# Redistribution of the expert-weight split and the softmax normalisation between GpSimd and VectorE in a fused token-mixer and expert kernel

A Trainium2 kernel in raw Bass, reviewed for correctness before it was run.

## The reference

~~~python
import numpy as np
import jax
import jax.numpy as jnp
def _softmax(x, axis=-1):
    return jax.nn.softmax(x, axis=axis)
def _gelu(x):
    return jax.nn.gelu(x, approximate=True)
def _silu(x):
    return jax.nn.silu(x)
def _sigmoid(x):
    return jax.nn.sigmoid(x)
def _layernorm(x, axis=-1, eps=1e-05):
    m = jnp.mean(x, axis=axis, keepdims=True)
    v = jnp.var(x, axis=axis, keepdims=True)
    return (x - m) / jnp.sqrt(v + eps)
def _scatter_add(tgt, idx, src, axis=0):
    return tgt.at[idx].add(src)
def _segment_sum(src, seg, n):
    return jax.ops.segment_sum(src, seg, n)
kernel_name = 'mk_early_fusion_d1_tok_img256_r4_c775e1'
def setup_inputs(seed: int=0):
    np.random.seed(seed)
    _w = jnp.asarray
    def _rec_inputs():
        import jax
        import jax.numpy as jnp
        _rk = jax.random.key(seed)
        x = -0.000395706 + 0.999959 * jax.random.normal(jax.random.fold_in(_rk, 1), (16, 1, 96, 96), jnp.float32)
        txt = -0.00371421 + 0.449605 * jax.random.normal(jax.random.fold_in(_rk, 2), (16, 128, 64), jnp.float32)
        return (x, txt)
    x, txt = _rec_inputs()
    def _L0_tok_setup():
        import jax, jax.numpy as jnp
        import numpy as np
        from jax import lax
        EMBED_DIM = 64
        key = jax.random.key(seed)
        ks = jax.random.split(key, 11)
        B, H, W = (64, 224, 224)
        D = EMBED_DIM
        x = jax.random.normal(ks[0], (B, 1, H, W), dtype=jnp.float32)
        conv_w = jax.random.normal(ks[1], (4, 1, 2, 2), dtype=jnp.float32) * 0.5
        conv_b = jax.random.normal(ks[2], (4,), dtype=jnp.float32) * 0.1
        s = 1.0 / np.sqrt(D)
        wq = jax.random.normal(ks[3], (D, D), dtype=jnp.float32) * s
        bq = jax.random.normal(ks[4], (D,), dtype=jnp.float32) * 0.02
        wk = jax.random.normal(ks[5], (D, D), dtype=jnp.float32) * s
        bk = jax.random.normal(ks[6], (D,), dtype=jnp.float32) * 0.02
        wv = jax.random.normal(ks[7], (D, D), dtype=jnp.float32) * s
        bv = jax.random.normal(ks[8], (D,), dtype=jnp.float32) * 0.02
        wo = jax.random.normal(ks[9], (D, D), dtype=jnp.float32) * s
        bo = jax.random.normal(ks[10], (D,), dtype=jnp.float32) * 0.02
        return {'x': x, 'conv_w': conv_w, 'conv_b': conv_b, 'wq': wq, 'bq': bq, 'wk': wk, 'bk': bk, 'wv': wv, 'bv': bv, 'wo': wo, 'bo': bo}
    _L0_tok_all = _L0_tok_setup()
    _L0_tok_in = {k: v for k, v in _L0_tok_all.items() if k in ('conv_w', 'conv_b', 'wq', 'bq', 'wk', 'bk', 'wv', 'bv', 'wo', 'bo')}
    del _L0_tok_all
    def _L0_attn_setup():
        import jax, jax.numpy as jnp
        import numpy as np
        import math
        D = 64
        K = 32
        B = 2
        L = 512
        MAX_SEQ = 2048
        PI = math.pi
        def _content_stream(x, Wk1, bk1, Wk2, bk2, Wq1, bq1, Wq2, bq2, Wvc, bvc):
            Bc, Lc, Dc = x.shape
            key_phase = jnp.tanh(jnp.tanh(x @ Wk1 + bk1) @ Wk2 + bk2) * PI
            query_phase = jnp.tanh(jnp.tanh(x @ Wq1 + bq1) @ Wq2 + bq2) * PI
            value = x @ Wvc + bvc
            cos_k = jnp.cos(key_phase)[..., None]
            sin_k = jnp.sin(key_phase)[..., None]
            v_e = value[:, :, None, :]
            mem_real = jnp.cumsum(cos_k * v_e, axis=1)
            mem_imag = jnp.cumsum(sin_k * v_e, axis=1)
            cos_q = jnp.cos(query_phase)[..., None]
            sin_q = jnp.sin(query_phase)[..., None]
            retrieved = (mem_real * cos_q + mem_imag * sin_q).sum(axis=2)
            positions = jnp.arange(1, Lc + 1, dtype=jnp.float32)
            norm = jnp.sqrt(positions * K)[None, :, None]
            return retrieved / norm
        def _pos_stream(x, base_phases, Wvp, bvp):
            Bc, Lc, Dc = x.shape
            phases = base_phases[:Lc][None]
            value = x @ Wvp + bvp
            cos_p = jnp.cos(phases)
            sin_p = jnp.sin(phases)
            mem_real = jnp.cumsum(value * cos_p, axis=1)
            mem_imag = jnp.cumsum(value * sin_p, axis=1)
            retrieved = mem_real * cos_p + mem_imag * sin_p
            positions = jnp.arange(1, Lc + 1, dtype=jnp.float32)
            return retrieved / jnp.sqrt(positions)[None, :, None]
        key = jax.random.key(seed)
        ks = jax.random.split(key, 24)
        s = 0.02
        inp = {}
        inp['x'] = jax.random.normal(ks[0], (B, L, D), dtype=jnp.float32)
        inp['base_phases'] = jax.random.normal(ks[1], (MAX_SEQ, D), dtype=jnp.float32) * PI
        inp['Wk1'] = jax.random.normal(ks[2], (D, D), dtype=jnp.float32) * s
        inp['bk1'] = jnp.zeros((D,), jnp.float32)
        inp['Wk2'] = jax.random.normal(ks[3], (D, K), dtype=jnp.float32) * s
        inp['bk2'] = jnp.zeros((K,), jnp.float32)
        inp['Wq1'] = jax.random.normal(ks[4], (D, D), dtype=jnp.float32) * s
        inp['bq1'] = jnp.zeros((D,), jnp.float32)
        inp['Wq2'] = jax.random.normal(ks[5], (D, K), dtype=jnp.float32) * s
        inp['bq2'] = jnp.zeros((K,), jnp.float32)
        inp['Wvc'] = jax.random.normal(ks[6], (D, D), dtype=jnp.float32) * s
        inp['bvc'] = jnp.zeros((D,), jnp.float32)
        inp['Wvp'] = jax.random.normal(ks[7], (D, D), dtype=jnp.float32) * s
        inp['bvp'] = jnp.zeros((D,), jnp.float32)
        inp['Wg1'] = jax.random.normal(ks[8], (D, D // 4), dtype=jnp.float32) * s
        inp['bg1'] = jnp.zeros((D // 4,), jnp.float32)
        inp['Wg2'] = jax.random.normal(ks[9], (D // 4, 2), dtype=jnp.float32) * s
        inp['bg2'] = jnp.zeros((2,), jnp.float32)
        inp['ln_g'] = jnp.ones((D,), jnp.float32)
        inp['ln_b'] = jnp.zeros((D,), jnp.float32)
        inp['Wo'] = jax.random.normal(ks[10], (D, D), dtype=jnp.float32) * s
        inp['bo'] = jnp.zeros((D,), jnp.float32)
        return inp
    _L0_attn_all = _L0_attn_setup()
    _L0_attn_in = {k: v for k, v in _L0_attn_all.items() if k in ('base_phases', 'Wk1', 'bk1', 'Wk2', 'bk2', 'Wq1', 'bq1', 'Wq2', 'bq2', 'Wvc', 'bvc', 'Wvp', 'bvp', 'Wg1', 'bg1', 'Wg2', 'bg2', 'ln_g', 'ln_b', 'Wo', 'bo')}
    del _L0_attn_all
    def _L0_ffn_setup():
        import jax, jax.numpy as jnp
        import numpy as np
        TOP_K = 2
        key = jax.random.key(seed)
        ks = jax.random.split(key, 4)
        B, L, D, H, E = (8, 1024, 64, 256, 8)
        s = 0.02
        return {'x': jax.random.normal(ks[0], (B, L, D), jnp.float32), 'Wg': jax.random.normal(ks[1], (D, E), jnp.float32) * s, 'bg': jnp.zeros((E,), jnp.float32), 'W1': jax.random.normal(ks[2], (E, D, H), jnp.float32) * s, 'b1': jnp.zeros((E, H), jnp.float32), 'W2': jax.random.normal(ks[3], (E, H, D), jnp.float32) * s, 'b2': jnp.zeros((E, D), jnp.float32)}
    _L0_ffn_all = _L0_ffn_setup()
    _L0_ffn_in = {k: v for k, v in _L0_ffn_all.items() if k in ('Wg', 'bg', 'W1', 'b1', 'W2', 'b2')}
    del _L0_ffn_all
    return {'x': x, 'txt': txt, 'L0_tok_conv_w': _L0_tok_in['conv_w'], 'L0_tok_conv_b': _L0_tok_in['conv_b'], 'L0_tok_wq': _L0_tok_in['wq'], 'L0_tok_bq': _L0_tok_in['bq'], 'L0_tok_wk': _L0_tok_in['wk'], 'L0_tok_bk': _L0_tok_in['bk'], 'L0_tok_wv': _L0_tok_in['wv'], 'L0_tok_bv': _L0_tok_in['bv'], 'L0_tok_wo': _L0_tok_in['wo'], 'L0_tok_bo': _L0_tok_in['bo'], 'L0_attn_base_phases': _L0_attn_in['base_phases'], 'L0_attn_Wk1': _L0_attn_in['Wk1'], 'L0_attn_bk1': _L0_attn_in['bk1'], 'L0_attn_Wk2': _L0_attn_in['Wk2'], 'L0_attn_bk2': _L0_attn_in['bk2'], 'L0_attn_Wq1': _L0_attn_in['Wq1'], 'L0_attn_bq1': _L0_attn_in['bq1'], 'L0_attn_Wq2': _L0_attn_in['Wq2'], 'L0_attn_bq2': _L0_attn_in['bq2'], 'L0_attn_Wvc': _L0_attn_in['Wvc'], 'L0_attn_bvc': _L0_attn_in['bvc'], 'L0_attn_Wvp': _L0_attn_in['Wvp'], 'L0_attn_bvp': _L0_attn_in['bvp'], 'L0_attn_Wg1': _L0_attn_in['Wg1'], 'L0_attn_bg1': _L0_attn_in['bg1'], 'L0_attn_Wg2': _L0_attn_in['Wg2'], 'L0_attn_bg2': _L0_attn_in['bg2'], 'L0_attn_ln_g': _L0_attn_in['ln_g'], 'L0_attn_ln_b': _L0_attn_in['ln_b'], 'L0_attn_Wo': _L0_attn_in['Wo'], 'L0_attn_bo': _L0_attn_in['bo'], 'L0_ffn_Wg': _L0_ffn_in['Wg'], 'L0_ffn_bg': _L0_ffn_in['bg'], 'L0_ffn_W1': _L0_ffn_in['W1'], 'L0_ffn_b1': _L0_ffn_in['b1'], 'L0_ffn_W2': _L0_ffn_in['W2'], 'L0_ffn_b2': _L0_ffn_in['b2']}
def reference(x, txt, L0_tok_conv_w, L0_tok_conv_b, L0_tok_wq, L0_tok_bq, L0_tok_wk, L0_tok_bk, L0_tok_wv, L0_tok_bv, L0_tok_wo, L0_tok_bo, L0_attn_base_phases, L0_attn_Wk1, L0_attn_bk1, L0_attn_Wk2, L0_attn_bk2, L0_attn_Wq1, L0_attn_bq1, L0_attn_Wq2, L0_attn_bq2, L0_attn_Wvc, L0_attn_bvc, L0_attn_Wvp, L0_attn_bvp, L0_attn_Wg1, L0_attn_bg1, L0_attn_Wg2, L0_attn_bg2, L0_attn_ln_g, L0_attn_ln_b, L0_attn_Wo, L0_attn_bo, L0_ffn_Wg, L0_ffn_bg, L0_ffn_W1, L0_ffn_b1, L0_ffn_W2, L0_ffn_b2):
    import jax
    import jax.numpy as jnp
    def _L0_tok_ref(x, conv_w, conv_b, wq, bq, wk, bk, wv, bv, wo, bo):
        import jax, jax.numpy as jnp
        import numpy as np
        from jax import lax
        EMBED_DIM = 64
        B = x.shape[0]
        D = EMBED_DIM
        feat = lax.conv_general_dilated(x, conv_w, window_strides=(2, 2), padding='VALID', dimension_numbers=('NCHW', 'OIHW', 'NCHW'))
        feat = feat + conv_b[None, :, None, None]
        qfeat = feat.reshape(B, -1)
        seq_len = qfeat.shape[1] // D
        qfeat = qfeat.reshape(B, seq_len, D)
        Q = jnp.einsum('bsd,ed->bse', qfeat, wq) + bq
        K = jnp.einsum('bsd,ed->bse', qfeat, wk) + bk
        V = jnp.einsum('bsd,ed->bse', qfeat, wv) + bv
        scores = jax.nn.softmax(jnp.einsum('bse,bte->bst', Q, K) / jnp.sqrt(jnp.float32(D)), axis=-1)
        attn_out = jnp.einsum('bst,bte->bse', scores, V)
        out = jnp.einsum('bse,fe->bsf', attn_out, wo) + bo
        return out
    def _L0_attn_ref(x, base_phases, Wk1, bk1, Wk2, bk2, Wq1, bq1, Wq2, bq2, Wvc, bvc, Wvp, bvp, Wg1, bg1, Wg2, bg2, ln_g, ln_b, Wo, bo):
        import jax, jax.numpy as jnp
        import numpy as np
        import math
        D = 64
        K = 32
        B = 2
        L = 512
        MAX_SEQ = 2048
        PI = math.pi
        def _content_stream(x, Wk1, bk1, Wk2, bk2, Wq1, bq1, Wq2, bq2, Wvc, bvc):
            Bc, Lc, Dc = x.shape
            key_phase = jnp.tanh(jnp.tanh(x @ Wk1 + bk1) @ Wk2 + bk2) * PI
            query_phase = jnp.tanh(jnp.tanh(x @ Wq1 + bq1) @ Wq2 + bq2) * PI
            value = x @ Wvc + bvc
            cos_k = jnp.cos(key_phase)[..., None]
            sin_k = jnp.sin(key_phase)[..., None]
            v_e = value[:, :, None, :]
            mem_real = jnp.cumsum(cos_k * v_e, axis=1)
            mem_imag = jnp.cumsum(sin_k * v_e, axis=1)
            cos_q = jnp.cos(query_phase)[..., None]
            sin_q = jnp.sin(query_phase)[..., None]
            retrieved = (mem_real * cos_q + mem_imag * sin_q).sum(axis=2)
            positions = jnp.arange(1, Lc + 1, dtype=jnp.float32)
            norm = jnp.sqrt(positions * K)[None, :, None]
            return retrieved / norm
        def _pos_stream(x, base_phases, Wvp, bvp):
            Bc, Lc, Dc = x.shape
            phases = base_phases[:Lc][None]
            value = x @ Wvp + bvp
            cos_p = jnp.cos(phases)
            sin_p = jnp.sin(phases)
            mem_real = jnp.cumsum(value * cos_p, axis=1)
            mem_imag = jnp.cumsum(value * sin_p, axis=1)
            retrieved = mem_real * cos_p + mem_imag * sin_p
            positions = jnp.arange(1, Lc + 1, dtype=jnp.float32)
            return retrieved / jnp.sqrt(positions)[None, :, None]
        pos_retrieved = _pos_stream(x, base_phases, Wvp, bvp)
        content_retrieved = _content_stream(x, Wk1, bk1, Wk2, bk2, Wq1, bq1, Wq2, bq2, Wvc, bvc)
        gates = jax.nn.softmax(jax.nn.relu(x @ Wg1 + bg1) @ Wg2 + bg2, axis=-1)
        combined = gates[:, :, 0:1] * pos_retrieved + gates[:, :, 1:2] * content_retrieved
        mu = combined.mean(axis=-1, keepdims=True)
        var = ((combined - mu) ** 2).mean(axis=-1, keepdims=True)
        normed = (combined - mu) / jnp.sqrt(var + 1e-05) * ln_g + ln_b
        return x + normed @ Wo + bo
    def _L0_ffn_ref(x, Wg, bg, W1, b1, W2, b2):
        import jax, jax.numpy as jnp
        import numpy as np
        TOP_K = 2
        B, L, D = x.shape
        E = W1.shape[0]
        xf = x.reshape(-1, D)
        gate_logits = xf @ Wg + bg
        top_w, top_i = jax.lax.top_k(gate_logits, TOP_K)
        top_w = jax.nn.softmax(top_w, axis=-1)
        w_dense = jnp.sum(jax.nn.one_hot(top_i, E, dtype=xf.dtype) * top_w[..., None], axis=1)
        out = jnp.zeros_like(xf)
        for e in range(E):
            h = jax.nn.gelu(xf @ W1[e] + b1[e], approximate=False)
            out = out + w_dense[:, e:e + 1] * (h @ W2[e] + b2[e])
        return out.reshape(B, L, D)
    h = _L0_tok_ref(x, L0_tok_conv_w, L0_tok_conv_b, L0_tok_wq, L0_tok_bq, L0_tok_wk, L0_tok_bk, L0_tok_wv, L0_tok_bv, L0_tok_wo, L0_tok_bo)
    h = jnp.concatenate([h, txt], axis=1)
    h = h + _L0_attn_ref(_layernorm(h, axis=-1), L0_attn_base_phases, L0_attn_Wk1, L0_attn_bk1, L0_attn_Wk2, L0_attn_bk2, L0_attn_Wq1, L0_attn_bq1, L0_attn_Wq2, L0_attn_bq2, L0_attn_Wvc, L0_attn_bvc, L0_attn_Wvp, L0_attn_bvp, L0_attn_Wg1, L0_attn_bg1, L0_attn_Wg2, L0_attn_bg2, L0_attn_ln_g, L0_attn_ln_b, L0_attn_Wo, L0_attn_bo)
    h = h + _L0_ffn_ref(_layernorm(h, axis=-1), L0_ffn_Wg, L0_ffn_bg, L0_ffn_W1, L0_ffn_b1, L0_ffn_W2, L0_ffn_b2)
    return h
_drawn_inputs = setup_inputs
def setup_inputs(seed=0):
    import zlib
    import numpy as np
    out = dict(_drawn_inputs(seed))
    spreads = {'L0_attn_bk1': (0.0, 0.8),
     'L0_attn_bk2': (0.0, 0.8),
     'L0_attn_bq1': (0.0, 0.8),
     'L0_attn_bq2': (0.0, 0.8),
     'L0_attn_bvc': (0.0, 0.1),
     'L0_attn_bvp': (0.0, 0.8),
     'L0_attn_bg1': (0.0, 0.8),
     'L0_attn_bg2': (0.0, 0.8),
     'L0_attn_ln_g': (1.0, 0.6),
     'L0_attn_ln_b': (0.0, 0.605),
     'L0_attn_bo': (0.0, 0.1),
     'L0_ffn_bg': (0.0, 0.1),
     'L0_ffn_b1': (0.0, 0.8),
     'L0_ffn_b2': (0.0, 0.1)}
    factors = {'L0_tok_bq': 4.559,
     'L0_tok_bk': 8.0,
     'L0_attn_base_phases': 8.0,
     'L0_attn_Wk1': 8.0,
     'L0_attn_Wk2': 8.0,
     'L0_attn_Wq1': 8.0,
     'L0_attn_Wq2': 8.0,
     'L0_attn_Wvp': 8.0,
     'L0_attn_Wg1': 8.0,
     'L0_attn_Wg2': 8.0,
     'L0_ffn_W1': 4.505,
     'L0_ffn_W2': 3.767}
    for name, (base, spread) in spreads.items():
        noise = np.random.default_rng([zlib.crc32(name.encode()), seed]).standard_normal(out[name].shape)
        drawn = base * np.exp(spread * noise) if base else spread * noise
        out[name] = jnp.asarray(drawn.astype(out[name].dtype))
    for name, factor in factors.items():
        out[name] = (out[name] * factor).astype(out[name].dtype)
    return out
~~~

## The kernel before

This version passed the check below.

Parts that the change does not touch are left out, as marked.

~~~python
from contextlib import ExitStack
import numpy as np
import concourse.bass as bass
from concourse import mybir
F32 = mybir.dt.float32
F32R = mybir.dt.float32r
ACT = mybir.ActivationFunctionType
ALU = mybir.AluOpType
AX = mybir.AxisListType
B, IMG, D, TXT = 16, 96, 64, 128
CH = 4
PATCH = (IMG // 2) ** 2 // D
SI = CH * PATCH
SC = SI // 2
L = SI + TXT
NP = B // 2
COLS = NP * L
NWIN = COLS // 128
GW = [min(4, NWIN - g) for g in range(0, NWIN, 4)]
NG = len(GW)
E, HID = 8, 256
MCH = [(m, min(128, L - m)) for m in range(0, L, 128)]
MOFF = [0, L, 2 * L - 128]
MEND = MOFF[2] + L - 256
EPS = 1e-5
WARM_UP = 10
LAST_PAIR = [min(512 * g + 128 * GW[g] - 1, COLS - 1) // L for g in range(NG)]
LAST_GROUP = [(L * b + L - 1) // 512 for b in range(NP)]
TWO_PI_1 = 6.28125
TWO_PI_2 = float(np.float32(np.round((2 * np.pi - TWO_PI_1) * 2 ** 22) / 2 ** 22))
TWO_PI_3 = float(np.float32(2 * np.pi - TWO_PI_1 - TWO_PI_2))
ROUND = 1.5 * 2.0 ** 23
PI32 = 3.1415925
COL = {}
for _name, _n in [("conv_w", 16), ("conv_b", 4), ("bq", 1), ("bk", 1), ("bv", 1), ("bo", 1),
                  ("kq1", 1), ("k2", 1), ("q2", 1), ("vp", 1), ("ln_g", 1), ("ln_b", 1), ("b1", 16),
                  ("sign", 1), ("sin_scale", 1), ("sin_bias", 1), ("half_pi", 1)]:
    COL[_name] = (sum(n for _, n in COL.values()), _n)
NCOL = sum(n for _, n in COL.values())
ROW = {}
for _name, _n in [("bvc", 64), ("bo", 64), ("bg1", 16), ("wg2", 32), ("bg2", 2), ("bg", 8), ("rank", 8)]:
    ROW[_name] = (sum(n for _, n in ROW.values()), _n)
NROW = sum(n for _, n in ROW.values())
SPL = {}
for _name, _n in [("kq1", 128), ("vc", 64), ("vp", 256), ("g1", 16), ("gate", 8)]:
    SPL[_name] = (sum(n for _, n in SPL.values()), _n)
NSPL = sum(n for _, n in SPL.values())
def make_plan():
    slots = {}
    def put(slot, order, stage, i):
        slots.setdefault(slot, []).append((order, stage, i))
    for b in range(NP):
        put(b, 0, "qkv", b)
        put(b + 1, 1, "scores", b)
        put(b + 1, 4.7, "exps", b)
        put(b + 2, 0.5, "probs_n", b)
        put(b + 2, 4.8, "w1_split", b)
        put(b + 2, 4.5, "probs_t", b)
        put(b + 3, 3, "mix", b)
        put(b + 4, 4, "tok_out", b)
    for g in range(NG):
        s = LAST_PAIR[g] + 5
        put(s, 5, "h0_t", g)
        put(s + 1, 1.2, "ln1_stats", g)
        put(s + 1, 7.2, "ln1_norm", g)
        put(s + 2, 6, "xn_t", g)
        put(s + 3, 7, "mix_gate", g)
        put(s + 2, 6.5, "residual", g)
        put(s + 4, 0.2, "gate_z", g)
        put(s + 4, 7.6, "gate_t", g)
        put(s + 5, 7.6, "gate_p", g)
    s3 = NP + 1
    for b in range(NP):
        put(s3 + b, 8, "hidden", b)
        put(s3 + b + 1, 7.5, "phases", b)
        put(s3 + b + 2, 0.4, "phase_abs", b)
        put(s3 + b + 2, 8.5, "content", b)
        put(s3 + b + 3, 0.5, "content_b", b)
    s4 = s3 + NP + 1
    for b in range(NP):
        put(s4 + b - 3, 8.6, "values", b)
        put(s4 + b - 2, 0.6, "streams", b)
        put(s4 if b < 2 else s4 + b - 2, 1 if b < 2 else 20, "trig", b)
        put(s4 + b, 8, "memory", b)
        put(s4 + b + 2, 1 if b == 0 else 7.5, "recall", b)
    s5 = s4 + NP + 2
    for g in range(NG):
        for e in range(E):
            put(s5 + E * g + e, 10, "expert", E * g + e)
            put(s5 + E * g + e + 1, 9, "wide", E * g + e)
            put(s5 + E * g + e + 1, 10.5, "expert_out", E * g + e)
        put(s5 + E * g + E + 1, 10.7, "finish", g)
    chain = ("combine", "ln2_stats", "ln2_norm", "norm_s", "attn_out", "ln3_stats", "ln3_norm", "xn2_t",
             "route", "route_t", "weights_t", "route_bias")
    first = ((0, 8.1), (0, 8.2), (1, 9), (3, 0.7), (3, 8.5), (3, 8.6), (5, 0.7), (6, 0.7),
             (6, 9), (7, 10.2), (8, 8.5), (8, 10.2))
    later = ((0, 10.2), (0, 12), (1, 11.1), (2, 10.2), (3, 10.2), (4, 0.2), (5, 11.4), (6, 10.2),
# ... lines 98 to 103 left out
PLAN = make_plan()
def fusion_block(nc, x_a, x_b, cols_d, tokw_d, phase_d, rows_d, attw_d, spl_d, txt_d, const_d, w1_d,
                 w2_d, b2_d, sel_d, out):
    with ExitStack() as ctx:
        def sb(name, shape, dt=F32):
            return ctx.enter_context(nc.sbuf_tensor(name, shape, dt))
        def sem(name):
            return ctx.enter_context(nc.semaphore(name))
# ... lines 112 to 119 left out
        spl_l = sb("spl_l", [128, NSPL], F32R)
        w1_h = sb("w1_h", [128, E * HID], F32R)
        w1_l = sb("w1_l", [128, E * HID], F32R)
        w2 = sb("w2", [128, 16, 64])
        b2_raw = sb("b2_raw", [32, 128])
# ... lines 125 to 140 left out
        featf = flat[:, 1152:2304].rearrange("p (b s) -> p b s", b=NP)
        w1_raw = sb("w1_raw", [128, E * HID])
        early = sb("early", [128, 3 * NP * SI])
        qs = early[:, 0:NP * SI].rearrange("p (b s) -> p b s", b=NP)
        ks = early[:, NP * SI:].rearrange("p (h b s) -> p h b s", h=2, b=NP)
        y = early[:, 0:4 * L].rearrange("p (n k t) -> p n k t", n=2, k=2)
        cum = early[:, 4 * L:8 * L].rearrange("p (n k t) -> p n k t", n=2, k=2)
        keyz = early[:, 8 * L:12 * L].rearrange("p (n h t) -> p n h t", n=2, h=2)
        vs = sb("vs", [128, 4, 256])
        early_p = sb("early_p", [128, 16 * SI])
        probs = early_p[:, 0:8 * SI].rearrange("p (n k s) -> p n k s", n=2, k=4)
        probs_t = early_p[:, 8 * SI:].rearrange("p (n h s) -> p n h s", n=2, h=2)
        mem = early_p[:, 0:4 * MEND].rearrange("p (n h s) -> p n h s", n=2, h=2)
        negmax = sb("negmax", [128, 2, 4])
        rsum = sb("rsum", [128, 2, 4])
        rinv = sb("rinv", [128, 2, 4])
        mixed = sb("mixed", [128, 2, SI])
        h0s = sb("h0s", [128, NP, L])
        h0f = h0s[:, :, :].rearrange("p b l -> p (b l)")
# ... lines 160 to 196 left out
        scaled = vs[:, :, :].rearrange("p (n a) c -> p n (a c)", n=2)
        acc = w1_raw[:, 0:1024].rearrange("p (n c) -> p n c", n=2)
        wide = w1_raw[:, 1024:2048].rearrange("p (n c) -> p n c", n=2)
        sel_raw = comb[0:32, :, :].rearrange("p n c -> p (n c)").rearrange("p (e c) -> p e c", e=E)
        ps = ctx.enter_context(nc.psum_tensor("ps", [128, 8, 512], F32))
        ld = {n: sem("ld_" + n) for n in ("pixa", "pixb", "cols", "tokw", "phase", "rows", "attw", "spl",
                                          "txt", "ident", "mask", "w1", "w2", "b2", "sel")}
        S = {n: sem(n) for n in (
            "conv", "qk_mm", "v_mm", "qk_sb", "v_sb", "score_mm", "rowmax", "exps", "rowinv", "pnorm",
            "pt_mm", "pt_v", "pt_a", "mix_mm", "mix_sb", "tok_mm", "h0_sb", "high0",
            "ht_mm", "h0t", "xt_mm", "xhl_sb", "mg_mm", "mg_z", "mg_t", "mg_p", "res_bo", "res_1",
            "split", "w1split", "hid_mm", "hid_sb", "vp_mm", "vp_used", "vc_mm", "vc_sb", "vc_b", "ph_mm", "ph_sb",
            "ph_abs", "trig_sb", "cum_sb", "pos_sb", "reduced", "base_abs", "base_trig", "base_n", "consts",
            "mem_mm", "mem_sb", "rec_mm", "rec_sb", "comb_mm", "comb_sb", "ns_mm", "ns_sb",
# ... lines 211 to 219 left out
        def row(name):
            a, n = ROW[name]
            return rows[:, a:a + n]
        def split(part, name):
            a, n = SPL[name]
            return part[:, a:a + n]
        def blocks(ap, width=64):
            return ap.rearrange("p (k d) -> p k d", d=width)
        def spread(ap, n, width=64):
            return ap.unsqueeze(2).to_broadcast([128, n, width])
        def over(ap, n):
            return ap.unsqueeze(1).to_broadcast([128, n, ap.shape[-1]])
        def nb(g):
            return 2 * GW[g]
        def cut(g):
            return slice(512 * g, 512 * g + 128 * GW[g])
        def xt_steps(g):
            return [range(w, min(w + 2, GW[g])) for w in range(0, GW[g], 2)]
        XT_DONE = [sum(len(xt_steps(k)) for k in range(g + 1)) for g in range(NG)]
        NXT = XT_DONE[-1]
        BLK_BEFORE = [sum(nb(k) for k in range(g)) for g in range(NG)]
        block = ctx.enter_context(nc.Block())
        @block.sync
        def _(sp):
            sp.dma_start(pix[:, 0, :, :], x_a).then_inc(ld["pixa"], 16)
            sp.dma_start(tokw[:, :], tokw_d).then_inc(ld["tokw"], 16)
            sp.dma_start(pix[:, 1, :, :], x_b).then_inc(ld["pixb"], 16)
            sp.dma_start(h0s[:, :, SI:L], txt_d).then_inc(ld["txt"], 16)
            sp.dma_start(spl_raw[:, :], spl_d).then_inc(ld["spl"], 16)
            sp.dma_start(attw[:, :], attw_d).then_inc(ld["attw"], 16)
            sp.dma_start(mask[:, :], const_d[:, 128:]).then_inc(ld["mask"], 16)
            sp.dma_start(w1_raw[:, :], w1_d).then_inc(ld["w1"], 16)
            sp.dma_start(w2[:, :, :], w2_d).then_inc(ld["w2"], 16)
            sp.dma_start(b2_raw[:, :], b2_d).then_inc(ld["b2"], 16)
            sp.dma_start(sel_raw, sel_d).then_inc(ld["sel"], 16)
            for g in range(NG):
                sp.wait_ge(S["out_sb"], g + 1)
                for h in range(2):
                    dst = out[COLS * h + 512 * g:COLS * h + 512 * g + 128 * GW[g], :]
                    src = res[:, cut(g)].rearrange("p (w h d) -> p w h d", h=2, d=64)[:, :, h, :]
                    sp.dma_start(dst.rearrange("(w p) d -> p w d", p=128), src).then_inc(S["stored"], 16)
            sp.wait_ge(S["stored"], 16 * 2 * NG)
        @block.gpsimd
        def _(pool):
            steps = [0]
            def link(ins):
                steps[0] += 1
                ins.then_inc(S["pchain"], 1)
                pool.wait_ge(S["pchain"], steps[0])
            pool.memset(ones[:, :], 1.0).then_inc(S["consts"], 1)
            link(pool.memset(minus_half[:, :], -0.5))
            link(pool.memset(ks[64:128, 0, :, :], 0.0))
            pool.memset(ks[0:64, 1, :, :], 0.0).then_inc(S["zeros"], 1)
            pool.wait_ge(S["zeros"], 1)
            pool.wait_ge(S["base_trig"], 1)
            pool.tensor_tensor(cos_n[:, :], cos_p[:, :], phase[:, 1, :], ALU.mult)
            pool.tensor_tensor(sin_n[:, :], sin_p[:, :], phase[:, 1, :], ALU.mult).then_inc(S["base_n"], 1)
            pool.wait_ge(S["base_n"], 1)
            def root(kind, g):
                pool.wait_ge(var_ok[kind], g + 1)
                pool.tensor_tensor(rstd[:, g % 2, 0:nb(g)], vare[:, g % 2, 0:nb(g)],
                                   minus_half[:, 0:nb(g)], ALU.pow).then_inc(rstd_ok[kind], 1)
            tail = MCH[2][1]
            for stage, i in PLAN:
                if stage == "probs_n":
                    pool.wait_ge(S["rowinv"], i + 1)
                    pool.tensor_tensor(probs[0:SC, i % 2, :, :], probs[0:SC, i % 2, :, :],
                                       rinv[0:SC, i % 2, :].unsqueeze(2).to_broadcast([SC, 4, SI]), ALU.mult)\
                        .then_inc(S["pnorm"], 1)
                elif stage == "ln1_stats":
                    root(0, i)
                elif stage == "ln1_norm":
                    pool.wait_ge(S["high0"], i + 1)
                    x = blocks(xn[:, i % 2, 0:128 * GW[i]])
                    n = nb(i)
                    pool.tensor_tensor(hl[:, i % 2, 0:n, 1, :], x, hl[:, i % 2, 0:n, 0, :], ALU.subtract)\
                        .then_inc(hl_ok[0], 1)
                elif stage == "residual":
                    pool.wait_ge(ld["rows"], 16)
                    pool.tensor_tensor(blocks(res[:, cut(i)]), blocks(res[:, cut(i)]),
                                       over(row("bo"), nb(i)), ALU.add).then_inc(S["res_bo"], 1)
                    pool.wait_ge(S["res_bo"], i + 1)
                    pool.tensor_tensor(res[:, cut(i)], res[:, cut(i)], xn[:, i % 2, 0:128 * GW[i]],
                                       ALU.add).then_inc(S["res_1"], 1)
                elif stage == "content_b":
                    pool.wait_ge(S["vc_sb"], i + 1)
                    pool.tensor_tensor(blocks(vc[:, i, 0:256]), blocks(vc[:, i, 0:256]), over(row("bvc"), 4), ALU.add)
                    pool.tensor_tensor(blocks(vc[0:tail, i, 256:384]), blocks(vc[0:tail, i, 256:384]),
                                       row("bvc")[0:tail, :].unsqueeze(1).to_broadcast([tail, 2, 64]), ALU.add)\
                        .then_inc(S["vc_b"], 1)
                elif stage == "streams":
                    if i == 0:
                        pool.wait_ge(S["score_mm"], NP)
                        pool.memset(keyz[:, :, :, :], 0.0).then_inc(S["key_zeros"], 1)
                    pool.wait_ge(S["cum_sb"], i + 1)
                    link(pool.tensor_tensor(cum[:, i % 2, 0, :], cum[:, i % 2, 0, :], cos_n[:, :], ALU.mult))
                    link(pool.tensor_tensor(cum[:, i % 2, 1, :], cum[:, i % 2, 1, :], sin_n[:, :], ALU.mult))
                    pool.tensor_tensor(h0s[:, i, :], cum[:, i % 2, 0, :], cum[:, i % 2, 1, :],
                                       ALU.add).then_inc(S["pos_sb"], 1)
# ... lines 319 to 331 left out
        def _(act):
# ... lines 333 to 350 left out
            for stage, i in PLAN:
                if stage == "qkv":
                    act.wait_ge(S["v_mm"], i + 1)
                    if i >= 4:
                        act.wait_ge(S["mix_mm"], i - 3)
                    act.activation(vs[0:SC, i % 4, :], ps[0:SC, 1, 0:256], ACT.Copy).then_inc(S["v_sb"], 1)
                elif stage == "exps":
                    act.wait_ge(S["rowmax"], i + 1)
                    for k in range(4):
                        ins = act.activation(probs[0:SC, i % 2, k, :],
                                             ps[0:SC, 2 + 2 * (i % 2) + k // 2, SI * (k % 2):SI * (k % 2) + SI],
                                             ACT.Exp, bias=negmax[0:SC, i % 2, k:k + 1],
                                             accum_out=rsum[0:SC, i % 2, k:k + 1])
                    ins.then_inc(S["exps"], 1)
                elif stage == "probs_t":
                    act.wait_ge(S["pt_mm"], i + 1)
                    act.activation(probs_t[0:SC, i % 2, 1, :], ps[0:SC, 3 + 2 * (i % 2), 0:2 * SI], ACT.Copy)\
                        .then_inc(S["pt_a"], 1)
                elif stage == "mix":
                    act.wait_ge(S["mix_mm"], i + 1)
                    act.activation(mixed[:, i % 2, :], ps[:, 1, 0:SI], ACT.Identity, bias=col("bv"))\
                        .then_inc(S["mix_sb"], 1)
                elif stage == "tok_out":
                    act.wait_ge(S["tok_mm"], i + 1)
                    act.activation(h0s[:, i, 0:SI], ps[:, 0, 0:SI], ACT.Identity, bias=col("bo"))\
                        .then_inc(S["h0_sb"], 1)
                elif stage == "h0_t":
# ... lines 378 to 409 left out
                elif stage == "trig":
# ... lines 411 to 418 left out
                    for h in range(2):
                        r = slice(64 * h, 64 * h + 64)
                        ins = act.activation(keyz[r, i % 2, h, :], trig[r, 0, L * i:L * i + L], ACT.Sin,
                                             scale=col("sin_scale", 0, 64 * h, 64 * h + 64),
# ... lines 423 to 462 left out
        def _(dve):
# ... lines 464 to 470 left out
            link(dve.tensor_scalar(turns[:, :], raw, float(1 / (2 * np.pi)), ROUND, ALU.mult, ALU.add))
            link(dve.tensor_scalar(turns[:, :], turns[:, :], ROUND, None, ALU.subtract))
            for part in (TWO_PI_1, TWO_PI_2, TWO_PI_3):
                link(dve.scalar_tensor_tensor(out=raw, in0=turns[:, :], scalar=-part, in1=raw,
                                              op0=ALU.mult, op1=ALU.add))
            dve.tensor_scalar(raw, raw, PI32, -PI32, ALU.min, ALU.max).then_inc(S["reduced"], 1)
# ... lines 477 to 490 left out
            def mixer_weights():
                dve.wait_ge(ld["spl"], 16)
                link(dve.tensor_copy(spl_h[:, :], spl_raw[:, :]))
                dve.tensor_tensor(spl_l[:, :], spl_raw[:, :], spl_h[:, :].bitcast(F32), ALU.subtract)\
                    .then_inc(S["split"], 1)
                dve.wait_ge(ld["rows"], 16)
# ... lines 497 to 499 left out
                wg2 = row("wg2").rearrange("p (a k) -> p a k", a=2)
                dve.tensor_tensor(gd[:, :], wg2[:, 0, :], wg2[:, 1, :], ALU.subtract)
                link(dve.tensor_tensor(gb[:, :], row("bg2")[:, 0:1], row("bg2")[:, 1:2], ALU.subtract))
            def small_weights():
                dve.wait_ge(ld["b2"], 16)
                dve.wait_ge(ld["sel"], 16)
                link(dve.tensor_copy(b2_h[:, :], b2_raw[:, :]))
                dve.tensor_tensor(b2_l[:, :], b2_raw[:, :], b2_h[:, :].bitcast(F32), ALU.subtract)
                dve.tensor_copy(sel[:, :, :], sel_raw).then_inc(S["small"], 1)
            def moments(kind, g, src):
# ... lines 510 to 515 left out
                dve.tensor_tensor(mvar[:, 0:n], st[:, :, 2], st[:, :, 5], ALU.add)
                link(dve.tensor_tensor(mdif[:, 0:n], st[:, :, 1], st[:, :, 4], ALU.subtract))
                dve.tensor_scalar(mean[:, g % 2, 0:n], msum[:, 0:n], 0.5, None, ALU.mult)
                link(dve.tensor_tensor(msq[:, 0:n], mdif[:, 0:n], mdif[:, 0:n], ALU.mult))
                link(dve.scalar_tensor_tensor(out=mvar[:, 0:n], in0=msq[:, 0:n], scalar=16.0,
# ... lines 521 to 523 left out
            def normalise(kind, g, src, dst):
                dve.wait_ge(rstd_ok[kind], g + 1)
                for k in range(nb(g)):
                    ins = dve.tensor_scalar(dst[:, 64 * k:64 * k + 64], src[:, 64 * k:64 * k + 64],
                                            mean[:, g % 2, k:k + 1], rstd[:, g % 2, k:k + 1],
                                            ALU.subtract, ALU.mult)
                return ins
            def split_tokens(kind, g):
# ... lines 532 to 537 left out
                link(high)
                dve.tensor_tensor(hl[:, g % 2, 0:n, 1, :], x, hl[:, g % 2, 0:n, 0, :], ALU.subtract)\
                    .then_inc(hl_ok[kind], 1)
            def pick(n, values, one_hot, best):
                link(dve.tensor_reduce(best, values, AX.X, ALU.max))
                link(dve.tensor_tensor(eq[:, 0:n, :], values, spread(best, n, 8), ALU.is_equal))
                link(dve.tensor_tensor(eq[:, 0:n, :], eq[:, 0:n, :], over(row("rank"), n), ALU.mult))
                link(dve.tensor_reduce(top[:, 3, 0:n], eq[:, 0:n, :], AX.X, ALU.max))
                link(dve.tensor_tensor(one_hot, eq[:, 0:n, :], spread(top[:, 3, 0:n], n, 8), ALU.is_equal))
            for stage, i in PLAN:
                if stage == "qkv":
                    dve.wait_ge(S["qk_mm"], i + 1)
                    dve.tensor_scalar(qs[:, i, :], ps[:, 0, 0:SI], col("bq"), float(D) ** -0.5, ALU.add, ALU.mult)
                    for h in range(2):
                        r = slice(64 * h, 64 * h + 64)
                        ins = dve.tensor_scalar(ks[r, h, i, :], ps[r, 0, SI:2 * SI],
                                                col("bk", 0, 64 * h, 64 * h + 64), None, ALU.add)
                    ins.then_inc(S["qk_sb"], 1)
                    if i == 0:
                        mixer_weights()
                        dve.wait_ge(ld["pixb"], 16)
                    if 1 <= i <= 3:
                        conv_tap(1, i)
                elif stage == "scores":
                    dve.wait_ge(S["score_mm"], i + 1)
                    b0 = 2 + 2 * (i % 2)
                    dve.tensor_reduce(negmax[0:SC, i % 2, :].rearrange("p (h c) -> p h c", h=2),
                                      ps[0:SC, b0:b0 + 2, 0:2 * SI].rearrange("p h (c t) -> p h c t", c=2),
                                      AX.X, ALU.max, negate=True).then_inc(S["rowmax"], 1)
                elif stage == "probs_n":
                    dve.wait_ge(S["exps"], i + 1)
                    dve.reciprocal(rinv[0:SC, i % 2, :], rsum[0:SC, i % 2, :]).then_inc(S["rowinv"], 1)
                elif stage == "w1_split":
                    if i == 0:
                        dve.wait_ge(ld["w1"], 16)
                    part = slice(E * HID // NP * i, E * HID // NP * (i + 1))
                    link(dve.tensor_scalar(w1_h[:, part], w1_raw[:, part], 1.0, None, ALU.mult))
                    dve.tensor_tensor(w1_l[:, part], w1_raw[:, part], w1_h[:, part].bitcast(F32), ALU.subtract)\
                        .then_inc(S["w1split"], 1)
                elif stage == "probs_t":
                    dve.wait_ge(S["pt_mm"], i + 1)
                    dve.tensor_copy(probs_t[0:SC, i % 2, 0, :], ps[0:SC, 2 + 2 * (i % 2), 0:2 * SI])\
                        .then_inc(S["pt_v"], 1)
                elif stage == "ln1_stats":
                    dve.wait_ge(S["h0t"], i + 1)
                    moments(0, i, res[:, cut(i)])
                elif stage == "ln1_norm":
                    if i >= 2:
                        dve.wait_ge(S["res_1"], i - 1)
                        dve.wait_ge(S["xt_mm"], XT_DONE[i - 2])
                    link(normalise(0, i, res[:, cut(i)], xn[:, i % 2, :]))
                    split_tokens(0, i)
                elif stage == "gate_z":
                    n = nb(i)
                    dve.wait_ge(S["mg_mm"], i + 1)
                    link(dve.tensor_reduce(gu[:, 0:n, :],
                                           ps[:, 6, 0:32 * n].rearrange("p (k a j) -> p k j a", a=2, j=16),
                                           AX.X, ALU.add))
                    link(dve.tensor_tensor(gu[:, 0:n, :], gu[:, 0:n, :], over(row("bg1"), n), ALU.add))
                    link(dve.scalar_tensor_tensor(out=gu[:, 0:n, :], in0=gu[:, 0:n, :], scalar=0.0,
                                                  in1=over(gd[:, :], n), op0=ALU.max, op1=ALU.mult))
                    link(dve.tensor_reduce(zg[:, i, 0:n], gu[:, 0:n, :], AX.X, ALU.add))
                    dve.tensor_scalar(zg[:, i, 0:n], zg[:, i, 0:n], gb[:, 0:1], None, ALU.add)\
                        .then_inc(S["mg_z"], 1)
                elif stage == "gate_p":
                    n = nb(i)
                    dve.wait_ge(S["mg_t"], i + 1)
                    dve.tensor_scalar(p0[:, i, 0:n], tg[:, i, 0:n], 0.5, 0.5, ALU.mult, ALU.add)
# ... lines 606 to 630 left out
                elif stage == "memory":
# ... lines 632 to 639 left out
                    dve.tensor_tensor(mem[0:tail, i % 2, :, full:MEND], ps[0:tail, b0:b0 + 2, full:MEND],
                                      mask[0:tail, full:MEND].unsqueeze(1).to_broadcast([tail, 2, tail]), ALU.mult)\
                        .then_inc(S["mem_sb"], 1)
                elif stage == "combine":
# ... lines 644 to 675 left out
                elif stage == "route":
                    n = nb(i)
                    dve.wait_ge(S["lg_mm"], i + 1)
                    dve.tensor_reduce(lg[:, 0:n, :], ps[:, 6, 0:16 * n].rearrange("p (k a j) -> p k j a", a=2, j=8),
                                      AX.X, ALU.add).then_inc(S["lg_sb"], 1)
                    dve.wait_ge(S["lg_sb"], i + 1)
                    link(dve.tensor_tensor(lg[:, 0:n, :], lg[:, 0:n, :], over(row("bg"), n), ALU.add))
                    pick(n, lg[:, 0:n, :], k1[:, 0:n, :], top[:, 0, 0:n])
                    link(dve.scalar_tensor_tensor(out=lg[:, 0:n, :], in0=k1[:, 0:n, :], scalar=-3.0e38,
                                                  in1=lg[:, 0:n, :], op0=ALU.mult, op1=ALU.add))
                    pick(n, lg[:, 0:n, :], k2[:, 0:n, :], top[:, 1, 0:n])
                    dve.tensor_tensor(dl[:, i, 0:n], top[:, 0, 0:n], top[:, 1, 0:n], ALU.subtract)\
                        .then_inc(S["route_d"], 1)
                elif stage == "route_t":
                    n = nb(i)
                    dve.wait_ge(S["route_t"], i + 1)
                    dve.tensor_scalar(top[:, 0, 0:n], tl[:, i, 0:n], 0.5, 0.5, ALU.mult, ALU.add)
                    link(dve.tensor_scalar(top[:, 1, 0:n], tl[:, i, 0:n], -0.5, 0.5, ALU.mult, ALU.add))
                    dve.tensor_tensor(k1[:, 0:n, :], k1[:, 0:n, :], spread(top[:, 0, 0:n], n, 8), ALU.mult)
                    link(dve.tensor_tensor(k2[:, 0:n, :], k2[:, 0:n, :], spread(top[:, 1, 0:n], n, 8), ALU.mult))
                    link(dve.tensor_tensor(k1[:, 0:n, :], k1[:, 0:n, :], k2[:, 0:n, :], ALU.add))
                    if i >= 1:
                        dve.wait_ge(S["wt_mm"], i)
                    wv = k1[:, 0:n, :].rearrange("p (w h) e -> p w (h e)", h=2)
                    link(dve.tensor_copy(wsp[:, 0:GW[i], 0, :].bitcast(F32R), wv))
                    dve.tensor_tensor(wsp[:, 0:GW[i], 1, :], wv, wsp[:, 0:GW[i], 0, :], ALU.subtract)\
                        .then_inc(S["route_w"], 1)
                elif stage == "route_bias":
                    n = 64 * nb(i)
                    dve.wait_ge(S["rb_mm"], i + 1)
                    if i == 0:
                        dve.wait_ge(S["w1split"], NP)
                    if i >= 2:
                        dve.wait_ge(S["fin_mm"], i - 1)
                    dve.tensor_copy(acc[:, i % 2, 0:n], ps[:, 7, 0:n]).then_inc(S["rb_sb"], 1)
                elif stage == "expert_out":
                    g = i // E
                    n = nb(g)
                    dve.wait_ge(S["e2_mm"], i + 1)
                    dve.wait_ge(S["wide_sb"], i + 1)
                    if i >= 2:
                        dve.wait_ge(S["acc_sb"], i - 1)
                    dve.tensor_tensor(scaled[:, i % 2, 0:64 * n], ps[:, 4 + i % 2, 0:64 * n],
                                      wide[:, i % 2, 0:64 * n], ALU.mult).then_inc(S["scaled_sb"], 1)
                elif stage == "finish":
                    n = 64 * nb(i)
                    dve.wait_ge(S["fin_mm"], i + 1)
                    dve.tensor_tensor(res[:, cut(i)], ps[:, 7, 0:n], res[:, cut(i)], ALU.add).then_inc(S["out_sb"], 1)
        @block.tensor
        def _(pe):
            def exact(outp, lhs_parts, rhs_parts, start=True, stop=True):
                pe.matmul(outp, lhs_parts[0], rhs_parts[0], start=start, stop=False)
                return pe.matmul(outp, lhs_parts[1], rhs_parts[1], start=False, stop=stop)
            reader = {}
            def take(bank, read_out, count):
                if bank in reader:
                    pe.wait_ge(*reader[bank])
                reader[bank] = (S[read_out], count)
            wq, wk, wo, wv = (tokw[:, 128 * k:128 * k + 128] for k in range(4))
            pe.wait_ge(S["consts"], 1)
            for _ in range(WARM_UP):
                pe.matmul(ps[:, 7, 0:L], ones[:, 0:128], ones[:, :], start=True, stop=True)
            for stage, i in PLAN:
                if stage == "qkv":
# ... lines 740 to 744 left out
                    if i >= 5:
                        pe.wait_ge(S["h0_sb"], i - 4)
                    pe.matmul(ps[:, 0, 0:SI], wq, featf[:, i, :], start=True, stop=True)
                    pe.matmul(ps[:, 0, SI:2 * SI], wk, featf[:, i, :], start=True, stop=True).then_inc(S["qk_mm"], 1)
                    if i >= 1:
                        pe.wait_ge(S["v_sb"], i)
                    if i >= 4:
                        pe.wait_ge(S["mix_sb"], i - 3)
                    for c in range(2):
                        ins = pe.matmul(ps[0:SC, 1, 128 * c:128 * c + 128], featf[:, i, SC * c:SC * c + SC], wv,
                                        start=True, stop=True)
                    ins.then_inc(S["v_mm"], 1)
                elif stage == "scores":
# ... lines 758 to 763 left out
                    for h in range(2):
                        for c in range(2):
                            ins = pe.matmul(ps[0:SC, 2 + 2 * (i % 2) + h, SI * c:SI * c + SI],
                                            qs[:, i, SC * c:SC * c + SC], ks[:, h, i, :], start=True, stop=True)
                    ins.then_inc(S["score_mm"], 1)
                elif stage == "probs_t":
                    pe.wait_ge(S["pnorm"], i + 1)
                    if i == 0:
                        pe.wait_ge(ld["ident"], 16)
                    for h in range(2):
                        for c in range(2):
                            for t in range(2):
                                ins = pe.transpose(ps[0:SC, 2 + 2 * (i % 2) + h, SI * t + SC * c:SI * t + SC * c + SC],
                                                   probs[0:SC, i % 2, 2 * h + c, SC * t:SC * t + SC],
                                                   ident[0:SC, 0:SC])
                    ins.then_inc(S["pt_mm"], 1)
                elif stage == "mix":
# ... lines 781 to 785 left out
                    for h in range(2):
                        for t in range(2):
                            k = 2 * t + h
                            ins = pe.matmul(ps[64 * h:64 * h + 64, 1, 0:SI], vs[0:SC, i % 4, 64 * k:64 * k + 64],
                                            probs_t[0:SC, i % 2, h, SI * t:SI * t + SI], start=(t == 0), stop=(t == 1))
                    ins.then_inc(S["mix_mm"], 1)
                elif stage == "tok_out":
                    pe.wait_ge(S["mix_sb"], i + 1)
                    pe.wait_ge(S["qk_sb"], min(i + 5, NP))
                    if i >= 1:
                        pe.wait_ge(S["h0_sb"], i)
                    pe.matmul(ps[:, 0, 0:SI], wo, mixed[:, i % 2, :], start=True, stop=True).then_inc(S["tok_mm"], 1)
                elif stage == "h0_t":
                    pe.wait_ge(S["h0_sb"], LAST_PAIR[i] + 1)
# ... lines 800 to 932 left out
                        c = 512 * i + 128 * (k // 2)
                        ins = pe.matmul(ps[:, 6, 16 * k:16 * k + 16], xhl[:, k % 2, c:c + 128],
                                        gate_hl[:, :, 16:24], start=True, stop=True)
                    ins.then_inc(S["lg_mm"], 1)
                elif stage == "weights_t":
                    pe.wait_ge(S["route_w"], i + 1)
                    take(6, "wt_sb", i + 1)
                    for w in range(GW[i]):
                        ins = pe.transpose(ps[0:32, 6, 128 * w:128 * w + 128],
                                           wsp[:, w, :, :].rearrange("p a k -> p (a k)"), ident[:, :])
                    ins.then_inc(S["wt_mm"], 1)
                elif stage == "route_bias":
                    take(7, "rb_sb", i + 1)
                    pe.wait_ge(S["wt_sb"], i + 1)
                    if i == 0:
                        pe.wait_ge(S["small"], 1)
                    x = wt[:, i % 2, 0:128 * GW[i]]
                    exact(ps[:, 7, 0:128 * GW[i]], (b2_h[:, :], b2_l[:, :]), (x, x)).then_inc(S["rb_mm"], 1)
                elif stage == "finish":
                    pe.wait_ge(S["acc_sb"], E * (i + 1))
                    take(7, "out_sb", i + 1)
                    for w in range(GW[i]):
                        ins = pe.transpose(ps[:, 7, 128 * w:128 * w + 128], acc[:, i % 2, 128 * w:128 * w + 128],
                                           ident[:, :])
                    ins.then_inc(S["fin_mm"], 1)
                elif stage == "expert":
                    g = i // E
                    n = 128 * GW[g]
                    if i == 0:
                        pe.wait_ge(S["w1split"], NP)
                        pe.wait_ge(S["vp_used"], NP)
                        pe.wait_ge(S["rec_sb"], NP)
                        pe.wait_ge(S["mem_sb"], NP)
                    pe.wait_ge(S["xhl_sb"], NXT + XT_DONE[g])
                    for j in range(2):
                        k = 2 * i + j
                        if k >= 2:
                            pe.wait_ge(S["gelu"], k - 1)
                        c = 128 * (2 * (i % E) + j)
                        wts = (w1_h[:, c:c + 128], w1_l[:, c:c + 128])
                        for h in range(2):
                            x = xhl[:, h, 512 * g:512 * g + n]
                            ins = exact(ps[:, 2 * j + h, 0:n], wts, (x, x))
                        ins.then_inc(S["e1_mm"], 1)
                elif stage == "wide":
                    g = i // E
                    n = 128 * GW[g]
                    pe.wait_ge(S["wt_sb"], g + 1)
                    if i >= 2:
                        pe.wait_ge(S["scaled_sb"], i - 1)
                    pe.matmul(ps[:, 4 + i % 2, 0:n], sel[:, i % E, :], wt[:, g % 2, 0:n], start=True, stop=True)\
                        .then_inc(S["wide_mm"], 1)
                elif stage == "expert_out":
                    g = i // E
                    n = 128 * GW[g]
                    pe.wait_ge(S["gelu"], 2 * i + 2)
                    pe.wait_ge(S["wide_sb"], i + 1)
                    if i == 0:
                        pe.wait_ge(ld["w2"], 16)
# ... lines 992 to 1004 left out
def kernel(**inputs):
# ... lines 1006 to 1033 left out
    for o, (m, size) in zip(MOFF, MCH):
        q = np.arange(m, L)
        k = np.arange(m, m + size)
        mask[0:size, o:o + L - m] = (q[None] >= k[:, None]) / np.sqrt(32 * pos[q])[None]
    b2 = np.zeros((2, 2, E, 2, D), np.float32)
    sel = np.zeros((2, 2, E, E, 2, D), np.float32)
# ... lines 1040 to 1044 left out
    arrays = {
# ... lines 1046 to 1057 left out
        "const": np.concatenate([np.eye(128, dtype=np.float32), mask], 1),
        "w1": _stack(ffn["W1"].transpose(1, 0, 2).reshape(64, E * HID)),
        "w2": ffn["W2"].reshape(16, 128, 64).transpose(1, 0, 2),
        "b2": b2.reshape(32, 128), "sel": sel.reshape(32, E, 128),
# ... lines 1062 to 1064 left out
    args = [nc.dram_tensor(k, v.shape, F32, kind="ExternalInput").ap() for k, v in arrays.items()]
    out = nc.dram_tensor("out_0", (B * L, D), F32, kind="ExternalOutput").ap()
# ... lines 1067 to 1070 left out
~~~

## The change

The change evens out the load of two engines in the opening phase. The high/low split of the first expert weights leaves VectorE, where it ran in eight slices, and becomes two whole-tile GpSimd instructions before the plan loop. The softmax normalisation moves the other way, so that VectorE multiplies the probabilities right after computing the reciprocal and the attention chain loses one engine hop. The `w1split` waits are adapted to the single increment, and one plan entry is moved next to its neighbours.

~~~diff
--- before.py
+++ after.py
@@ -53,9 +53,8 @@
         put(b, 0, "qkv", b)
         put(b + 1, 1, "scores", b)
         put(b + 1, 4.7, "exps", b)
         put(b + 2, 0.5, "probs_n", b)
-        put(b + 2, 4.8, "w1_split", b)
         put(b + 2, 4.5, "probs_t", b)
         put(b + 3, 3, "mix", b)
         put(b + 4, 4, "tok_out", b)
     for g in range(NG):
@@ -63,10 +62,10 @@
         put(s, 5, "h0_t", g)
         put(s + 1, 1.2, "ln1_stats", g)
         put(s + 1, 7.2, "ln1_norm", g)
         put(s + 2, 6, "xn_t", g)
+        put(s + 2, 6.5, "residual", g)
         put(s + 3, 7, "mix_gate", g)
-        put(s + 2, 6.5, "residual", g)
         put(s + 4, 0.2, "gate_z", g)
         put(s + 4, 7.6, "gate_t", g)
         put(s + 5, 7.6, "gate_p", g)
     s3 = NP + 1
@@ -274,20 +273,19 @@
             pool.wait_ge(S["base_trig"], 1)
             pool.tensor_tensor(cos_n[:, :], cos_p[:, :], phase[:, 1, :], ALU.mult)
             pool.tensor_tensor(sin_n[:, :], sin_p[:, :], phase[:, 1, :], ALU.mult).then_inc(S["base_n"], 1)
             pool.wait_ge(S["base_n"], 1)
+            pool.wait_ge(ld["w1"], 16)
+            link(pool.tensor_scalar(w1_h[:, :], w1_raw[:, :], 1.0, None, ALU.mult))
+            pool.tensor_tensor(w1_l[:, :], w1_raw[:, :], w1_h[:, :].bitcast(F32), ALU.subtract)\
+                .then_inc(S["w1split"], 1)
             def root(kind, g):
                 pool.wait_ge(var_ok[kind], g + 1)
                 pool.tensor_tensor(rstd[:, g % 2, 0:nb(g)], vare[:, g % 2, 0:nb(g)],
                                    minus_half[:, 0:nb(g)], ALU.pow).then_inc(rstd_ok[kind], 1)
             tail = MCH[2][1]
             for stage, i in PLAN:
-                if stage == "probs_n":
-                    pool.wait_ge(S["rowinv"], i + 1)
-                    pool.tensor_tensor(probs[0:SC, i % 2, :, :], probs[0:SC, i % 2, :, :],
-                                       rinv[0:SC, i % 2, :].unsqueeze(2).to_broadcast([SC, 4, SI]), ALU.mult)\
-                        .then_inc(S["pnorm"], 1)
-                elif stage == "ln1_stats":
+                if stage == "ln1_stats":
                     root(0, i)
                 elif stage == "ln1_norm":
                     pool.wait_ge(S["high0"], i + 1)
                     x = blocks(xn[:, i % 2, 0:128 * GW[i]])
@@ -566,15 +564,12 @@
                                       AX.X, ALU.max, negate=True).then_inc(S["rowmax"], 1)
                 elif stage == "probs_n":
                     dve.wait_ge(S["exps"], i + 1)
                     dve.reciprocal(rinv[0:SC, i % 2, :], rsum[0:SC, i % 2, :]).then_inc(S["rowinv"], 1)
-                elif stage == "w1_split":
-                    if i == 0:
-                        dve.wait_ge(ld["w1"], 16)
-                    part = slice(E * HID // NP * i, E * HID // NP * (i + 1))
-                    link(dve.tensor_scalar(w1_h[:, part], w1_raw[:, part], 1.0, None, ALU.mult))
-                    dve.tensor_tensor(w1_l[:, part], w1_raw[:, part], w1_h[:, part].bitcast(F32), ALU.subtract)\
-                        .then_inc(S["w1split"], 1)
+                    dve.wait_ge(S["rowinv"], i + 1)
+                    dve.tensor_tensor(probs[0:SC, i % 2, :, :], probs[0:SC, i % 2, :, :],
+                                      rinv[0:SC, i % 2, :].unsqueeze(2).to_broadcast([SC, 4, SI]), ALU.mult)\
+                        .then_inc(S["pnorm"], 1)
                 elif stage == "probs_t":
                     dve.wait_ge(S["pt_mm"], i + 1)
                     dve.tensor_copy(probs_t[0:SC, i % 2, 0, :], ps[0:SC, 2 + 2 * (i % 2), 0:2 * SI])\
                         .then_inc(S["pt_v"], 1)
@@ -703,9 +698,9 @@
                 elif stage == "route_bias":
                     n = 64 * nb(i)
                     dve.wait_ge(S["rb_mm"], i + 1)
                     if i == 0:
-                        dve.wait_ge(S["w1split"], NP)
+                        dve.wait_ge(S["w1split"], 1)
                     if i >= 2:
                         dve.wait_ge(S["fin_mm"], i - 1)
                     dve.tensor_copy(acc[:, i % 2, 0:n], ps[:, 7, 0:n]).then_inc(S["rb_sb"], 1)
                 elif stage == "expert_out":
@@ -958,9 +953,9 @@
                 elif stage == "expert":
                     g = i // E
                     n = 128 * GW[g]
                     if i == 0:
-                        pe.wait_ge(S["w1split"], NP)
+                        pe.wait_ge(S["w1split"], 1)
                         pe.wait_ge(S["vp_used"], NP)
                         pe.wait_ge(S["rec_sb"], NP)
                         pe.wait_ge(S["mem_sb"], NP)
                     pe.wait_ge(S["xhl_sb"], NXT + XT_DONE[g])
~~~

## The check

The check is the build for the chip, then a run in the instruction-level simulator with its race detector on. The run must end, and the outputs must be finite and agree with the reference within bounds. The ways it can end:

A. it passes
B. a data race: two accesses to the same memory (SBUF, PSUM or DRAM) that nothing orders, a PSUM bank conflict among them
C. a semaphore race: a wait that different increments can meet, or an increment or clear that is not ordered with a wait and can change what the wait sees
D. deadlock or hang: instructions wait on each other for ever, whether the build finds the cycle, the simulator stops, or the run times out
E. NaN or inf turns up in an output or on the way
F. wrong values: finite, but they differ from the reference by more than the check allows
G. a read of memory that was never written or still holds another tile's data, or an access out of bounds
H. the build refuses the kernel: no space, an operand or instruction that the hardware rules do not allow, or a check of the builder such as low-precision accumulation
I. the chip stops the program with an error

## The review, before the run

**Expert-weight split on GpSimd.** `w1_raw` is filled by the SP queue. That DMA is issued with no wait in front of it, and Pool now has `pool.wait_ge(ld["w1"], 16)`, so no cycle can form there. `w1_h` is written under `link(...)`, which increments `pchain` and waits for the new count before the subtract reads `w1_h`. The Trainium skill's GPSIMD Engine Reference says consecutive Pool instructions are not a barrier; the link covers this pair.

**Counts of `w1split`.** There were 8 increments (NP = 8) and there is now one. Both visible waits, in DVE `route_bias` and PE `expert`, changed from `NP` to 1. The increment sits on the second instruction, which follows completion of the first, so one increment proves both tiles are written and `w1_raw` is no longer read. A wait left at 8 in an unshown line would hang; none is visible.

**Reuse of `w1_raw`.**
- `acc` is columns 0:1024. DVE writes it first in `route_bias` 0, after `dve.wait_ge(S["w1split"], 1)`.
- `wide` is columns 1024:2048. It is filled after `wide_mm`. PE issues `wide` 0 one slot after `expert` 0, where it waited for `w1split`, so Pool, PE and the reader of `wide_mm` are chained.
- The DMA write is ordered before both through Pool's `ld["w1"]` wait.
- `w1_h` and `w1_l` have their own allocations. Apart from the subtract's own read of `w1_h`, their only visible readers are the `expert` matmuls, behind the same wait.

**Softmax normalisation on DVE.**
- `probs[i % 2]` is written by four ACT activations, and the increment of `exps` is on the last. DVE waits for `exps >= i + 1`.
- The reciprocal increments `rowinv`, and DVE waits for `rowinv >= i + 1` before reading `rinv`. The skill's VectorE page says its DRAIN does not make a same-engine read-after-write safe, so this wait is needed, and it is present.
- `pnorm` still gets one increment per pair, and PE still waits for `pnorm >= i + 1` before the transposes.
- Second use of a buffer: ACT's `exps` i+2 needs `rowmax` i+3, which needs the scores matmul i+2. That matmul reuses the banks of transposes i, which waited for `pnorm` i+1. The bank waits in front of scores are unshown but unchanged. The same chain protects `rinv` and `rsum`.
- Shapes are the old ones: [72, 4, 144] times a broadcast [72, 4]. Both SBUF inputs start at partition 0.

**Deadlock.** At slot b+2, order 0.5, DVE already waited for `exps` b, which ACT reaches at slot b+1, order 4.7. The added wait is on DVE's own preceding instruction. PE's transposes come at order 4.5 of the same slot. DVE's only earlier wait there on another engine is for `qk_mm`, which PE issues at order 0. Pool's `base_trig` wait is unchanged. Pool loses the per-pair `rowinv` waits; `root`, `ln1_norm`, `residual`, `content_b` and `streams` carry their own waits (`var_ok`, `high0`, `ld["rows"]` and `res_bo`, `vc_sb`, `score_mm` and `cum_sb`).

**Plan order.** `residual` keeps slot s+2 and order 6.5, and `mix_gate` keeps s+3 and order 7. Assuming the unshown flattening orders entries by slot and order, the moved `put` line changes nothing. No visible engine branch still expects `w1_split`.

**Numerics and build rules.** Least trust goes to `pool.tensor_scalar(w1_h[:, :], w1_raw[:, :], 1.0, None, ALU.mult)`, a GpSimd write to an F32R tile. It needs the operation accepted there and the output rounded on write as it was from VectorE. The tile keeps its F32R dtype and the arguments are those of the old DVE call. If Pool kept more bits, the low part would shrink to match, so any error should stay near F32R precision. The split feeds the experts only, not the routing decision. GpSimd touches no PSUM in the changed code. The normalisation is the same product on another engine.

No changed access was found unordered, and no changed count is wrong in the code shown.

Chances: A 87%, B 3%, C 1%, D 2%, E 0.5%, F 2%, G 0.5%, H 3.5%, I 0.5%.

Forecast: A

## The result

The version passed the check.

## Which parts matter

Each of these was run through the same check:

- the change without its part at lines 278 to 278 (from `def root(kind, g):`) of the kernel before: deadlocked ("DeadlockException: Deadlock detected! / simulate(): machine quiescent with 26 timeline(s) still parked — deadlock: /   core 0 I-1709: parked on SemWait { wait: SyncWait { sync_type: semaphore, id: 175, ant_name: Some("route_t"), wait_mode: sem_ge_imm, wait_value: Some(1), wait_reg: None }, receive_overhead_ns: 7 }")
- the change without its part at lines 570 to 576 (from `elif stage == "w1_split":`) of the kernel before: deadlocked ("DeadlockException: Deadlock detected! / simulate(): machine quiescent with 42 timeline(s) still parked — deadlock: /   core 0 I-101: parked on DeviceAcquire { device: Engine { engine: Pool, component: WAIT_STAGE }, role: OTHER, parts: DeviceParts { mask: 65535, mode: 0 } }")
- the change without its part at lines 707 to 962 (from `dve.wait_ge(S["w1split"], NP)`) of the kernel before: deadlocked ("DeadlockException: Deadlock detected! / simulate(): machine quiescent with 26 timeline(s) still parked — deadlock: /   core 0 I-1713: parked on SemWait { wait: SyncWait { sync_type: semaphore, id: 175, ant_name: Some("route_t"), wait_mode: sem_ge_imm, wait_value: Some(1), wait_reg: None }, receive_overhead_ns: 7 }")

## Why

The change moves two jobs between engines. It stands because each job kept exactly one producer, and every visible wait matches that producer's new count.

**The weight split.** Pool now runs it before the plan loop, behind `pool.wait_ge(ld["w1"], 16)`. Pool's subtract cannot read `w1_h` early, because `link(...)` increments `pchain` on the first instruction and waits for the new count. The second instruction carries `.then_inc(S["w1split"], 1)`, so a count of 1 means that both tiles are complete and `w1_raw` has been read.

The semaphore used to reach NP = 8 and now stops at 1. Both visible waits were lowered with it: DVE in `route_bias` 0 and PE in `expert` 0. The reuse of `w1_raw` as `acc` begins after the DVE wait.

Two runs show that this pairing is needed.
- Without the Pool block, `w1split` has no incrementer and stays at 0, against waits for 1. The run deadlocked.
- With the waits left at `NP`, the count reaches 1 against 8. The run deadlocked too.

Both messages print a wait for `route_t` to reach 1, not `w1split`. In DVE's code, `route_t` 0 waits with `dve.wait_ge(S["route_t"], i + 1)`. `first`, if the left-out lines use it for group 0, places it at (7, 10.2), before `route_bias` at (8, 10.2). If that is the printed waiter, DVE had not reached its own `w1split` wait, and the visible `w1split` waiter left is PE in `expert` 0. How PE's stop reaches `route_t` goes through left-out lines, so that link is inference. Both runs report 26 parked timelines. The numbers I-1709 and I-1713 differ by four, which fits the four Pool instructions, two of them waits, missing from the first run, if waits are numbered.

**The normalisation.** DVE waits for `exps`, writes `rinv`, increments `rowinv`, waits for `rowinv` to reach `i + 1`, and multiplies `probs` in place. `.then_inc(S["pnorm"], 1)` stays at one increment per pair.

The run without the DVE part shows what it carries. Pool's branch is gone and DVE does only the reciprocal, so `pnorm` stays at 0. PE, in code order, stops at `probs_t` 0 on `pe.wait_ge(S["pnorm"], i + 1)` and never issues the transposes or anything after them. That run left 42 timelines parked; it prints only a Pool instruction waiting for Pool's wait stage. What held that stage is not printed. The first visible Pool wait in the loop is on `var_ok`, far downstream of the stopped PE.

**Reuse of `probs[i % 2]`.** PE's transposes i (slot i+2, order 4.5) precede its scores i+2 (slot i+3, order 1), and they waited for `pnorm` i+1. ACT's `exps` i+2 waits for `rowmax` i+3, which follows that scores matmul. ACT therefore cannot overwrite probabilities that DVE is still scaling or PE still reading.

**Not settled.** Dropping `dve.wait_ge(S["rowinv"], i + 1)` or the `link` on Pool's first instruction: not run. Either should leave a read after write on one engine without a semaphore. The moved `residual` entry on its own: not run; its slot and order are unchanged. The removed `w1_split` plan entry on its own: not run. The pass shows that the values stay within bounds, not that Pool's F32R output equals VectorE's bit for bit.

## On a chip

The pass does not show that GpSimd rounds its write to the F32R tile `w1_h` on a chip as the simulator does; nothing shown covers that. The same-engine dependencies rest on the code's own semaphore waits. The VectorE page calls for the one on `rowinv`. The GPSIMD page names its hazard for partitions that a different core wrote; Pool's subtract reads in each core the partitions which that core wrote, so the page does not by itself show that the `link` is needed there.

## The review in hindsight

The forecast was right. The deciding step was the count: "There were 8 increments (NP = 8) and there is now one. Both visible waits, in DVE `route_bias` and PE `expert`, changed from `NP` to 1." The review added that a wait left at 8 would hang, and the run with the old waits did deadlock.

It also checked that `pnorm` kept one increment per pair after changing engines. The run without the DVE part shows that this increment is what lets the chain proceed.

For reuse of `probs`, it leaned partly on bank waits that are not shown. PE's own code order is enough: transposes i, already gated by `pnorm`, come before scores i+2. The conclusion is the same.

The place it trusted least, the GpSimd write to an F32R tile, was accepted by the build and stayed within the bounds of the check.

## What to carry to other kernels

When work moves to another engine or is merged into fewer instructions, recount each completion semaphore: the old producer must go, the new one must increment, and every wait must be set to the new count that covers the work it needs. Here a missing producer and a stale wait value each deadlocked. The printed waiter can be far from the cause: two of these deadlocks printed `route_t` although the count that had been broken was `w1split`. When producer and consumer end up on the same engine, as the reciprocal and the multiply do here on VectorE, keep a semaphore wait between them: the Trainium skill's VectorE page says that engine's DRAIN does not make such a read safe.
